# A change to a kernel

A Trainium2 kernel in Tile for eight cores. Each change is traced through the code before it is run; then its result is given, and at the end why.

## The inputs

From the reference program:

~~~python
kernel_name = 'mk_seq_preln_d1_jaxref_r8_6217fe'
~~~

The reference program's inputs, by name, type and shape, before any split over the cores:

~~~text
L0_attn_x: bfloat16 [8, 1024, 128]
L0_attn_proj_w: bfloat16 [2, 128, 512]
L0_attn_proj_b: bfloat16 [2, 512]
L0_attn_reto_w: bfloat16 [2, 128, 128]
L0_attn_reto_b: bfloat16 [2, 128]
L0_attn_ln1_g: bfloat16 [2, 128]
L0_attn_ln1_b: bfloat16 [2, 128]
L0_attn_ln2_g: bfloat16 [2, 128]
L0_attn_ln2_b: bfloat16 [2, 128]
L0_attn_ffn1_w: bfloat16 [2, 128, 512]
L0_attn_ffn1_b: bfloat16 [2, 512]
L0_attn_ffn2_w: bfloat16 [2, 512, 128]
L0_attn_ffn2_b: bfloat16 [2, 128]
L0_attn_lnf_g: bfloat16 [128]
L0_attn_lnf_b: bfloat16 [128]
L0_ffn_weights: bfloat16 [128, 128]
L0_ffn_scale: bfloat16 [128]
L0_ffn_bias: bfloat16 [128]
~~~

## The kernel

This version passes the check below. Parts that the changes do not touch are left out, as marked.

~~~python
import numpy as np
from concourse import bass
import ml_dtypes
from concourse import mybir
from concourse.libnrt import PhysicalAddress
from concourse.replica_groups import get_dma_mask_from_physical, logical_to_physical_core_id
F32 = mybir.dt.float32
BF = mybir.dt.bfloat16
U32 = mybir.dt.uint32
A = mybir.AluOpType
AF = mybir.ActivationFunctionType
ET = mybir.EngineType
EPS = 1e-5
NH = 4
T = 1024 // NH
NT = T // 128
def input_shard_spec():
    return {"L0_attn_x": (("core_a", "core_b", "hbm"), None, None)}
def _consts():
    f = np.arange(128)
    gam = 1.0 - 2.0 ** (-5.0 - (f // 8).astype(np.float64))
    tok = np.arange(T)
    dq = gam[:, None] ** tok[None, :]
    dk = gam[:, None] ** (-tok[None, :])
    jm = ((f[:, None] // 8) % 4 == np.arange(4)[None, :]).astype(np.float64)
    sm = ((f[:, None] % 32) // 8 == np.arange(32)[None, :] // 8).astype(np.float64)
    smg = sm * (gam ** T)[:, None]
    cf = np.concatenate([dq, dk, smg], axis=1).astype(np.float32)
    ident = np.eye(128)
    cen = np.eye(128) - 1.0 / 128
    tri = (np.arange(64)[None, :] >= (f[:, None] % 64)).astype(np.float64)
    cb = np.concatenate([ident, cen, np.full((128, 2), 1.0 / 128)], axis=1)
    ct = np.concatenate([sm, np.tile(tri, (1, 8)), np.repeat(jm, T, axis=1)], axis=1)
    return cf, cb.astype(ml_dtypes.bfloat16), ct.astype(ml_dtypes.bfloat16)
class Bank:
    def __init__(self):
        self.users = 0
        self.tile = None
        self.idx = None
    def f(self):
        return self.tile[:]
    def b(self):
        return self.tile[:].bitcast(BF)
class Fill(int):
    pass
class Op:
    __slots__ = ("eng", "dur", "fn", "deps", "succ", "banks", "rank", "cols", "pairs", "wcols", "t0", "t1", "avail", "bias", "kw", "n", "lab")
TICK, PHASE, WARM = 3413.0, 1874.0, 3060.0
class Plan:
    LAT = {ET.PE: 200, ET.DVE: 160, ET.Activation: 170, ET.Pool: 170}
    def __init__(self):
        self.ops, self.wr, self.rd, self.at, self.bias, self.labs = [], {}, {}, {}, 0, {}
    def op(self, eng, dur, fn, r=(), w=(), cols=0, pairs=1, wcols=None):
        o = Op()
        o.eng, o.dur, o.fn, o.cols, o.pairs = eng, dur, fn, cols, pairs
        o.n = len(self.ops)
        o.wcols = cols if wcols is None else wcols
        o.deps, o.succ, o.avail, o.bias = set(), [], 0, self.bias
        r, w = list(r), list(w)
        o.kw = [k for k in w if not isinstance(k, Bank)]
        lab = "%s:%s:%s" % (eng.name if hasattr(eng, "name") else eng, o.kw[0] if o.kw else "", "" if o.kw else [k for k in r if not isinstance(k, Bank)][:1])
        self.labs[lab] = self.labs.get(lab, 0) + 1
        o.lab = "%s:%d" % (lab, self.labs[lab])
        o.banks = list(dict.fromkeys([k for k in r + w if isinstance(k, Bank)]))
        for b in o.banks:
            b.users += 1
        for k in r:
            o.avail = max(o.avail, self.at.get(k, 0))
            o.deps.update(self.wr.get(k, ()))
            self.rd.setdefault(k, []).append(o)
        for k in w:
            o.deps.update(self.wr.get(k, ()))
            o.deps.update(self.rd.get(k, ()))
        for k in w:
            self.wr[k] = [o]
            self.rd[k] = []
        o.deps.discard(o)
        for d in o.deps:
            d.succ.append(o)
        self.ops.append(o)
        return o
    def lat(self, a, b):
        if a.eng == b.eng:
            return 0 if a.eng == ET.PE else (130 if a.eng == ET.DVE else 60)
        return self.LAT[a.eng]
    def order(self, nbanks, start):
        count, state = {}, {}
        def rate(t):
            k = int((t + PHASE) // TICK)
            if k not in state:
                full = count.get(k - 1, 0) >= WARM
                run = 0
                while full and count.get(k - 1 - run, 0) >= WARM:
                    run += 1
                state[k] = 1.2 if not full else (2.4 if run == 1 else 1.95)
            return state[k]
        def spread(t, d, n):
            while d > 0:
                k = int((t + PHASE) // TICK)
                e = min(d, (k + 1) * TICK - PHASE - t)
                count[k] = count.get(k, 0) + n * e / d
                n -= n * e / d
                t, d = t + e, d - e
                if e <= 0:
                    break
        def pedur(o, t):
            return o.dur + max(28.5 * o.pairs, o.cols / rate(t))
        for o in reversed(self.ops):
            d = o.dur + (max(28.5 * o.pairs, o.cols / 2.0) if o.eng == ET.PE else 0)
            o.rank = d + JIT.get(o.lab, 0) + max((self.lat(o, s) + s.rank for s in o.succ), default=0)
            o.bias = max([o.bias] + [s.bias for s in o.succ])
        for o in self.ops:
            o.rank += o.bias
        free = dict(start)
        left = {o: len(o.deps) for o in self.ops}
        ready = {e: [] for e in self.LAT}
        def push(o):
            ready[o.eng].append((max([o.avail] + [d.t1 + self.lat(d, o) for d in o.deps]), o))
        for o in self.ops:
            if not o.deps:
                push(o)
        banks = [0.0] * nbanks
        out, done = [], 0
        while done < len(self.ops):
# ... lines 125 to 139 left out
            if e == ET.PE:
                while True:
                    t = free[e]
                    k = int((t + PHASE) // TICK)
                    n = 512
                    while n >= 64 and n / rate(t) + 5 > st - t:
                        n //= 2
                    if n < 64 or count.get(k, 0) > WARM + CAP:
                        break
                    idle = [(f, i) for i, f in enumerate(banks) if f is not None and f <= t]
                    if not idle:
                        break
                    fill = Fill(n)
                    fill.bank = min(idle)[1]
                    out.append((t, fill))
                    d = max(28.5, n / rate(t))
                    spread(t, d, n)
                    free[e] += d
            for b in need:
                t, i = min((t, i) for i, t in enumerate(banks) if t is not None)
                b.idx, banks[i] = i, None
            d = o.dur
            if e == ET.PE:
                d = pedur(o, st)
                spread(st, d, o.wcols)
            o.t0, o.t1 = st, st + d
            free[e] = o.t1
            for b in o.banks:
                b.users -= 1
                if b.users == 0:
                    banks[b.idx] = o.t1 + 200
            ready[e].remove((rt, o))
            for s in o.succ:
                left[s] -= 1
                if left[s] == 0:
                    push(s)
            out.append((st, o))
            done += 1
        out.sort(key=lambda p: p[0])
        return out
JIT = {
# ... lines 181 to 426 left out
    "Pool:('rs', 1)::2": 500,
    "Pool:('rs', 3)::1": 1865,
    "Pool:('w2s', 0, 1)::1": -1016,
    "Pool:('w2s', 1, 1)::1": 119,
# ... lines 431 to 433 left out
    "Pool:send::4": -969,
    "Pool:sg::1": -4303,
    "Pool:sgc::1": -386,
    "Pool:wfin2::1": 640,
}
CAP = 1400
OPT = {"bias": [5800, 3825, 2948, -8553], "P": "PPPDPDPAADDPADPAPPPAADDPDPDAPDDA", "w2": "PAPPAAAA", "vz": "DDDA", "ng": "22222222", "q4": "DDDDDDDD", "xe": "AADADADADADAAAAA", "eb": "BSSBBSSSBSBSSSSB", "gb": "BBSBBSBSSBBSBBBS"}
def kernel(tc, ins, outs):
    nc = tc.nc
    x, out = ins["L0_attn_x"], outs[0]
    D = {k: ins["L0_attn_" + k] for k in ("proj_w", "proj_b", "reto_w", "reto_b", "ln1_g", "ln1_b", "ln2_g", "ln2_b",
                                          "ffn1_w", "ffn1_b", "ffn2_w", "ffn2_b", "lnf_g", "lnf_b")}
    wgt, scl, bia = ins["L0_ffn_weights"], ins["L0_ffn_scale"], ins["L0_ffn_bias"]
    cf_np, cb_np, ct_np = _consts()
    cf_d = nc.inline_tensor(cf_np, name="cf_d")
    cb_d = nc.inline_tensor(cb_np, name="cb_d")
    ct_d = nc.inline_tensor(ct_np, name="ct_d")
    V, S, G, PE, sy = nc.vector, nc.scalar, nc.gpsimd, nc.tensor, nc.sync
    with tc.sbuf_pool(name="cst", bufs=1) as cp, tc.psum_pool(name="ps", bufs=1) as pp:
        plan = Plan()
        bank_tiles = [pp.tile([128, 512], F32, name=f"bank{i}") for i in range(8)]
        tiles = {}
        def tl(key, shape, dt=BF):
            if key not in tiles:
                tiles[key] = cp.tile(shape, dt, name="_".join(str(k) for k in key))
            return tiles[key]
        def after(inst, first):
            tc.add_manual_dep(inst.ins, first.ins.name, mybir.DependencyInfo(mybir.DependencyClass.NoSync, mybir.DependencyReason.DATA), reason="psum bank start")
        def mm(o, l, r, start, stop=True, pos=None):
            kw = {} if pos is None else {"tile_position": pos}
            return PE.matmul(o, lhsT=l, rhs=r, start=start, stop=stop, skip_group_check=True, **kw)
        def pe(fn, r, w, cols, pairs=1, wcols=None, dur=5):
            return plan.op(ET.PE, dur, fn, r, w, cols, pairs, wcols)
        def dve(dur, fn, r=(), w=()):
            return plan.op(ET.DVE, dur, fn, r, w)
        def act(dur, fn, r=(), w=()):
            return plan.op(ET.Activation, dur, fn, r, w)
        def pool(dur, fn, r=(), w=()):
            return plan.op(ET.Pool, dur, fn, r, w)
        xin = [cp.tile([128, NT, 128], BF, name=f"xin{h}") for h in range(NH)]
        xv = x[0].rearrange("(h p j) d -> h p j d", h=NH, j=NT)
        rowsA = cp.tile([12, 128], BF, name="rowsA")
        cb = cp.tile([128, cb_np.shape[1]], BF, name="cb")
        ct = cp.tile([128, ct_np.shape[1]], BF, name="ct")
        cf = cp.tile([128, cf_np.shape[1]], F32, name="cf")
        pw = [cp.tile([128, 512], BF, name=f"pw{l}") for l in range(2)]
        pbrow = cp.tile([1, 2, 256], BF, name="pbrow")
        fbrow = cp.tile([1, 2, 512], BF, name="fbrow")
        wox = [cp.tile([128, 128], BF, name=f"wox{l}") for l in range(2)]
        w1 = [cp.tile([128, 512], BF, name=f"w1{l}") for l in range(2)]
        w2 = [cp.tile([128, 4, 128], BF, name=f"w2{l}") for l in range(2)]
        wq = cp.tile([128, 128], BF, name="wq")
        biasb = cp.tile([128, 128], BF, name="biasb")
# ... lines 487 to 499 left out
        rowsB = cp.tile([nB, 128], BF, name="rowsB")
        at = plan.at
        scr = cp.tile([128, 2], BF, name="scr")
        zeros = cp.tile([128, 512], BF, name="zeros")
        sy.dma_start(out=xin[0][:], in_=xv[0])
# ... lines 505 to 507 left out
        S.dma_start(out=cb[:], in_=cb_d[:, :])
        sy.dma_start(out=rowsA[0:2, :], in_=D["ln1_g"][:, :])
        S.dma_start(out=rowsA[2:4, :], in_=D["ln1_b"][:, :])
        sy.dma_start(out=rowsA[4:12, :], in_=D["proj_b"][:, :].rearrange("l (c f) -> (l c) f", c=4))
        S.dma_start(out=pw[0][:], in_=D["proj_w"][0])
        sy.dma_start(out=pbrow[:], in_=D["proj_b"][:, 256:512].unsqueeze(0))
        sy.dma_start(out=xin[1][:], in_=xv[1])
        sy.dma_start(out=cf[:], in_=cf_d[:, :])
        sy.dma_start(out=xin[2][:], in_=xv[2])
        sy.dma_start(out=ct[:], in_=ct_d[:, :])
        sy.dma_start(out=xin[3][:], in_=xv[3])
        at.update({("xin", 0): 2140, "cb": 2630, "rowsA": 3400, ("pw", 0): 4260, "pbrow": 4300, ("xin", 1): 4860, "cf": 5920, ("xin", 2): 6120, "ct": 7360, ("xin", 3): 7560,
                   ("wox", 0): 7920, "rowsB": 10000, "fbrow": 10400, ("w1", 0): 11150, ("w2", 0): 11890, ("pw", 1): 12260, ("wox", 1): 12840, ("w1", 1): 13400, ("w2", 1): 14140, "wq": 14320, "biasb": 14500})
        for l in range(2):
            sy.dma_start(out=wox[l][:], in_=D["reto_w"][l])
            if l == 0:
                for ap, r, n in rows:
                    sy.dma_start(out=rowsB[r:r + n, :], in_=ap)
                sy.dma_start(out=fbrow[:], in_=D["ffn1_b"][:, :].unsqueeze(0))
            sy.dma_start(out=w1[l][:], in_=D["ffn1_w"][l])
            sy.dma_start(out=w2[l][:], in_=D["ffn2_w"][l].rearrange("(c p) o -> p c o", c=4))
            if l == 0:
                sy.dma_start(out=pw[1][:], in_=D["proj_w"][1])
        sy.dma_start(out=wq[:], in_=wgt[:, :])
        sy.dma_start(out=biasb[:], in_=bia[:].unsqueeze(0).to_broadcast([128, 128]))
        dq, dk, smg = cf[:, 0:T], cf[:, T:2 * T], cf[:, 2 * T:2 * T + 32]
        ident, cen, mcol = cb[:, 0:128], cb[:, 128:256], cb[:, 256:257]
        smask, tri, jmx = ct[:, 0:32], ct[:, 32:544], ct[:, 544:544 + 4 * T].rearrange("p (j n) -> p j n", j=4)
        nhalf = cp.tile([128, 4], F32, name="nhalf")
        onesr = cp.tile([128, 256], BF, name="onesr")
        vexp = [cp.tile([128, NT, 16, 32], BF, name=f"vexp{h}") for h in range(NH)]
        colsA = cp.tile([128, 12], F32, name="colsA")
        colsAb = cp.tile([128, 12], BF, name="colsAb")
        colsB = cp.tile([128, nB], F32, name="colsB")
        colsBb = cp.tile([128, nB], BF, name="colsBb")
        mine = [cp.tile([128, T], BF, name=f"mine{h}") for h in range(NH)]
        every = [cp.tile([128, 7, T], BF, name=f"every{h}") for h in range(NH)]
        def nat(ap):
            return ap.rearrange("d (p j) -> d j p", j=NT)
        def nat2(ap):
            return ap.rearrange("d (j p) -> d j p", j=NT)
        def tnat(ap):
            return ap.rearrange("d (t a n) -> d t a n", a=2, n=64)
        def vrow(h, t, g):
            v = vexp[h][:, t, 4 * g:4 * g + 4, :].rearrange("p j c -> p (j c)")
            return bass.AP(tensor=v.tensor, offset=v.offset, ap=[list(v.ap[0]), [40, 4], [1, 8]])
        def vdiag(h):
            v = vexp[h][:].rearrange("p t h c -> p (t h c)")
            return bass.AP(tensor=v.tensor, offset=v.offset, ap=[list(v.ap[0]), [128, 4 * NT], [40, 4], [1, 8]])
        def col(nm, i=0, b=False):
            o = off[nm] + i
            return (colsBb if b else colsB)[:, o:o + 1]
        W = [dict() for _ in range(2)]
        def prep_cols(rws, c, cbf, n, k):
            p = Bank()
            pe(lambda: PE.transpose(p.b()[:, 0:n], rws[:], ident[0:n, 0:n]), ["rows" + k, "cb"], [p], n, dur=185)
            dve(90, lambda: V.tensor_copy(c[:], p.b()[:, 0:n]), [p], ["cols" + k])
            dve(90, lambda: V.tensor_copy(cbf[:], p.b()[:, 0:n]), [p], ["colsb" + k])
        def prep_proj(l):
            w = W[l]
            if l == 0:
                gc = cp.tile([128, 128], BF, name="gc")
                dve(163, lambda: V.tensor_scalar(gc[:], cen, colsA[:, 0:1], None, op0=A.mult), ["cb", "colsA"], ["gc"])
                p = Bank()
                pe(lambda: mm(p.f(), gc[:], pw[0][:], True), ["gc", ("pw", 0)], [p], 512)
                w["p"] = cp.tile([128, 512], BF, name="pwc")
# ... lines 574 to 577 left out
            w["bqk"] = cp.tile([128, 2], F32, name=f"bqk{l}")
            w["row"] = cp.tile([128, 256], BF, name=f"row{l}")
            pool(200, lambda: G.memset(w["row"][:].bitcast(U32), 0), [], [("row0", l)])
            q = Bank()
            def f():
                for i in range(2):
                    mm(q.f()[:, 256 + i:257 + i], pw[l][:, 128 * i:128 * i + 128], colsAb[:, 2 + l:3 + l], True)
                mm(q.f()[0:1, 0:256], colsAb[:, 2 + l:3 + l], pw[l][:, 256:512], True, stop=False)
                mm(q.f()[0:1, 0:256], onesr[0:1, 0:1], pbrow[:, l], False)
# ... lines 587 to 589 left out
        def prep_wo(l):
            w = W[l]
            w["o"] = cp.tile([128, 128], BF, name=f"wos{l}")
            mo = cp.tile([128, 1], F32, name=f"mo{l}")
            junk = tl(("junk",), [128, 128])
            act(200, lambda: S.activation(junk[:], wox[l][:], AF.Copy, scale=-0.5 / 128, accum_out=mo[:]), [("wox", l)], [("mo", l), "junk"])
            pool(570, lambda: G.tensor_scalar(w["o"][:], wox[l][:], 0.5, mo[:, 0:1], op0=A.mult, op1=A.add), [("wox", l), ("mo", l)], [("wo", l)])
        def prep_ffn(l):
            w = W[l]
            pc = Bank()
            def f():
                mm(pc.f()[:, 0:1], cen, col("reto_b", l, True), True)
                mm(pc.f()[:, 1:2], cen, col("ffn2_b", l, True), True)
                for c in range(4):
                    mm(pc.f()[:, 2 + c:3 + c], w1[l][:, 128 * c:128 * c + 128], col("ln2_b", l, True), True)
            pe(f, ["colsbB", ("w1", l), "cb"], [pc], 6, 6)
            w["boc"] = cp.tile([128, 2], F32, name=f"boc{l}")
            dve(70, lambda: V.tensor_copy(w["boc"][:], pc.f()[:, 0:2]), [pc], [("boc", l)])
            w["b1c"] = cp.tile([128, 4], F32, name=f"b1c{l}")
            o = off["ffn1_b"] + 4 * l
            dve(75, lambda: V.tensor_tensor(w["b1c"][:], pc.f()[:, 2:6], colsB[:, o:o + 4], op=A.add), [pc, "colsB"], [("b1c", l)])
            w["br"] = cp.tile([128, 768], BF, name=f"br{l}")
            pool(420, lambda: G.memset(w["br"][:].bitcast(U32), 0), [], [("br0", l)])
            p, q = Bank(), Bank()
            def f():
                mm(p.f()[0:1, 0:128], col("reto_b", l, True), cen, True)
                mm(p.f()[0:1, 128:256], col("ffn2_b", l, True), cen, True)
            pe(f, ["colsbB", "cb"], [p], 256, 2, 256, 110)
            act(265, lambda: S.activation(w["br"][0:1, 0:256], p.f()[0:1, 0:256], AF.Copy), [p, ("br0", l)], [("bo", l)])
            def f():
                mm(q.f()[0:1, :], col("ln2_b", l, True), w1[l][:], True, stop=False)
                mm(q.f()[0:1, :], onesr[0:1, 0:1], fbrow[:, l], False)
            pe(f, ["colsbB", ("w1", l), "fbrow"], [q], 1024, 2, 520, 220)
            act(478, lambda: S.activation(w["br"][0:1, 256:768], q.f()[0:1, :], AF.Copy), [q, ("br0", l)], [("b1", l)])
            w["2"] = cp.tile([128, 4, 128], BF, name=f"w2s{l}")
            m2 = cp.tile([128, 4], F32, name=f"m2{l}")
            junk = tl(("junk",), [128, 128])
            for c in range(4):
                act(200, lambda c=c: S.activation(junk[:], w2[l][:, c, :], AF.Copy, scale=-1.0 / 128, accum_out=m2[:, c:c + 1]), [("w2", l)], [("m2", l, c), "junk"])
                if OPT["w2"][4 * l + c] == "A":
                    act(300, lambda c=c: S.activation(w["2"][:, c, :], w2[l][:, c, :], AF.Identity, bias=m2[:, c:c + 1]), [("w2", l), ("m2", l, c)], [("w2s", l, c)])
                else:
                    pool(570, lambda c=c: G.tensor_scalar(w["2"][:, c, :], w2[l][:, c, :], m2[:, c:c + 1], None, op0=A.add), [("w2", l), ("m2", l, c)], [("w2s", l, c)])
        wfin = cp.tile([128, 256], BF, name="wfin")
        def prep_fin():
            for h in range(NH):
                act(400, lambda h=h: S.activation(tl(("xbT", h), [128, T])[:], tl(("xT", h), [128, T])[:], AF.Identity, bias=col("lnf_b")), [("xT", h), "colsB"], [("xbT", h)])
            s = cp.tile([128, 128], F32, name="sg")
            sm = cp.tile([128, 1], F32, name="sgm")
            sc = cp.tile([128, 128], BF, name="sgc")
            junk = tl(("junk",), [128, 128])
            pool(600, lambda: G.tensor_scalar(s[:], wq[:], 0.0, 2.0, op0=A.is_ge, op1=A.mult), ["wq"], ["sg"])
            act(300, lambda: S.activation(junk[:], s[:], AF.Copy, scale=1.0 / 128, accum_out=sm[:]), ["sg"], ["sgm", "junk"])
            pool(760, lambda: G.tensor_scalar(sc[:], s[:], sm[:, 0:1], col("scale"), op0=A.subtract, op1=A.mult), ["sg", "sgm", "colsB"], ["sgc"])
            p = Bank()
            pe(lambda: PE.transpose(p.b()[:, 0:128], sc[:], ident), ["sgc", "cb"], [p], 128)
            act(160, lambda: S.activation(wfin[:, 0:128], p.b()[:, 0:128], AF.Copy), [p], ["wfin"])
            pool(230, lambda: G.tensor_copy(wfin[:, 128:256], ident), ["cb"], ["wfin2"])
        def rbcast(rs, key):
            R = Bank()
            def f():
                for t in range(NT):
                    mm(R.f()[:, 128 * t:128 * t + 128], rs[:, t:t + 1].to_broadcast([128, 128]), ident, True)
            pe(f, [key, "cb"], [R], T, NT)
            return R
        def front(h):
            st = tl(("st", h), [128, NT, 6], F32)
            mv = tl(("mv", h), [128, NT, 2], F32)
            vv = tl(("vv", h), [128, 2, NT], F32)
            rr = tl(("rr", h), [128, 2, NT])
            xT, xc, hT = tl(("xT", h), [128, T]), tl(("xc", h, 0), [128, T]), tl(("hT", h), [128, T])
# ... lines 661 to 665 left out
            dve(71, lambda: V.tensor_scalar(vv[:, 1], mv[:, :, 1], 1.0 + EPS, EPS * EPS, op0=A.mult, op1=A.add), ks, [("vv", h, 1)])
            dve(71, lambda: V.tensor_scalar(vv[:, 0], mv[:, :, 1], EPS, None, op0=A.add), ks, [("vv", h, 0)])
            for i in (1, 0):
                pool(665, lambda i=i: G.tensor_tensor(rr[:, i], vv[:, i], nhalf[:, 0:NT], op=A.pow), [("vv", h, i)], [("rr", h, i)])
            p = Bank()
            def f():
                for j in range(NT):
                    PE.transpose(p.b()[:, 128 * j:128 * j + 128], xin[h][:, j, :], ident)
            pe(f, [("xin", h), "cb"], [p], T, NT)
            act(265, lambda: S.activation(nat(xT[:]), nat2(p.b()[:, 0:T]), AF.Copy), [p], [("xT", h)])
            for d, o, k in ((hT, 1, ("hT", h)), (xc, 0, ("xc", h, 0))):
                R = rbcast(rr[:, o], ("rr", h, o))
                dve(335, lambda d=d, R=R: V.tensor_tensor(nat(d[:]), nat2(R.f()[:, 0:T]), nat(xT[:]), op=A.mult), [R, ("xT", h)], [k])
        nln = [0]
        def evac(p, bias, kb, h, xn, kn):
            sq = tl(("sq", h), [128, T])
            n = nln[0]
            nln[0] += 1
            src = p.f
            if bias is None:
                act(265, lambda: S.activation(sq[:], src()[:, 0:T], AF.Square), [p], [("sq", h)])
                if OPT["xe"][n] == "A":
                    act(265, lambda: S.activation(xn[:], src()[:, 0:T], AF.Copy), [p], [kn])
                else:
                    dve(335, lambda: V.tensor_copy(xn[:], src()[:, 0:T]), [p], [kn])
            else:
                act(365, lambda: S.activation(sq[:], src()[:, 0:T], AF.Square, bias=bias), [p, kb], [("sq", h)])
                if OPT["xe"][n] == "A":
                    act(365, lambda: S.activation(xn[:], src()[:, 0:T], AF.Identity, bias=bias), [p, kb], [kn])
                else:
                    dve(395, lambda: V.tensor_scalar(xn[:], src()[:, 0:T], bias, None, op0=A.add), [p, kb], [kn])
        def rstd_bcast(h):
            sq, ve, rs = tl(("sq", h), [128, T]), tl(("ve", h), [128, NT], F32), tl(("rs", h), [128, NT])
            p = Bank()
            def f():
                for t in range(NT):
                    mm(p.f()[:, t:t + 1], sq[:, 128 * t:128 * t + 128], mcol, True)
            pe(f, [("sq", h), "cb"], [p], NT, NT)
            dve(69, lambda: V.tensor_scalar(ve[:], p.f()[:, 0:NT], EPS, None, op0=A.add), [p], [("ve", h)])
            pool(665, lambda: G.tensor_tensor(rs[:], ve[:], nhalf[:, 0:NT], op=A.pow), [("ve", h)], [("rs", h)])
            return rbcast(rs, ("rs", h))
        def lnorm(h, xc, kx, gcol, kg):
            R = rstd_bcast(h)
            hT = tl(("hT", h), [128, T])
            dve(395, lambda: V.scalar_tensor_tensor(hT[:], xc[:], gcol, R.f()[:, 0:T], op0=A.mult, op1=A.mult), [R, kx, kg], [("hT", h)])
        def attn(l, h, xc, kx, xn, kn):
            w = W[l]
            hT = tl(("hT", h), [128, T])
            kh = ("hT", h)
            qp, kp, q4 = tl(("qp", h), [128, T]), tl(("kp", h), [128, T]), tl(("q4", h), [128, 4, T])
            for i, d, dec, k in ((0, qp, dq, "qp"), (1, kp, dk, "kp")):
                p = Bank()
                pe(lambda p=p, i=i: mm(p.f()[:, 0:T], w["p"][:, 128 * i:128 * i + 128], hT[:], True), [kh, ("wp", l)], [p], T)
                dve(395, lambda p=p, i=i, d=d, dec=dec: V.scalar_tensor_tensor(d[:], p.f()[:, 0:T], w["bqk"][:, i:i + 1], dec, op0=A.add, op1=A.mult),
                    [p, ("bqk", l), "cf"], [(k, h)])
            dve(610, lambda: V.tensor_tensor(q4[:], qp[:].unsqueeze(1).to_broadcast([128, 4, T]), jmx, op=A.mult), [("qp", h), "ct"], [("q4", h)])
            pv = Bank()
            vx = vexp[h]
            def f():
                mm(pv.f()[:, 0:T].rearrange("p (t f) -> p t f", t=NT), onesr[:, 0:128], w["row"][:, 0:128].unsqueeze(1).to_broadcast([128, NT, 128]), True, stop=False)
                for t in range(NT):
                    mm(pv.f()[:, 128 * t:128 * t + 128], hT[:, 128 * t:128 * t + 128], w["p"][:, 256:384], False)
            pe(f, [kh, ("wp", l), ("vrow", l)], [pv], 2 * T, 1 + NT, 2 * T)
            act(265, lambda: S.activation(vdiag(h), pv.f()[:, 0:T].rearrange("p (t g j e) -> p (t g) j e", g=4, j=4, e=8), AF.Copy), [pv] + [("vz", h)], [("vt", h)])
            pk = Bank()
            kt = tl(("kt", h), [128, NT, 128])
            def f():
                for t in range(NT):
                    PE.transpose(pk.b()[:, 128 * t:128 * t + 128], kp[:, 128 * t:128 * t + 128], ident)
            pe(f, [("kp", h), "cb"], [pk], T, NT)
            act(265, lambda: S.activation(kt[:].rearrange("p t f -> p (t f)"), pk.b()[:, 0:T], AF.Copy), [pk], [("kt", h)])
            z = Bank()
            th, u = tl(("th", h), [128, T]), tl(("u", h), [128, T])
            def f():
                mm(z.f()[:, 0:T], w["row"][:, 128:256], onesr[:, 0:T], True, stop=False)
                mm(z.f()[:, 0:T], w["p"][:, 384:512], hT[:], False)
            pe(f, [kh, ("wp", l), ("vrow", l)], [z], 2 * T, 2)
            act(265, lambda: S.activation(th[:], z.f()[:, 0:T], AF.Tanh, scale=0.5), [z], [("th", h)])
            dve(335, lambda: V.scalar_tensor_tensor(u[:], th[:], 1.0, z.f()[:, 0:T], op0=A.add, op1=A.mult), [("th", h), z], [("u", h)])
            P = tl(("P", h), [128, 4, 512])
            ng = int(OPT["ng"][NH * l + h])
            for gp in range(4 // ng):
                sc = [Bank() for _ in range(ng)]
                def f(sc=sc, gp=gp):
                    for t in range(2):
                        for a in range(2):
                            for i in range(ng):
                                g = ng * gp + i
                                t0 = t * 128 + a * 64
                                scv = sc[i].f().rearrange("p (t j n) -> p t j n", t=2, j=4)
                                mm(scv[64 * a:64 * a + 64, t], kp[32 * g:32 * g + 32, t0:t0 + 64], q4[32 * g:32 * g + 32, :, t0:t0 + 64], True, pos=(32 * g, 64 * a))
                pe(f, [("kp", h), ("q4", h)], sc, 512, 1, 128 * ng, 200)
                for i in range(ng):
                    g = ng * gp + i
                    o = OPT["P"][16 * l + 4 * h + g]
                    b = sc[i]
                    if o in "PA":
                        pr = tl(("pr", h, g % 2), [128, 512])
                        act(478, lambda b=b, pr=pr: S.activation(pr[:], b.f(), AF.Copy), [b], [("pr", h, g % 2)])
                        if o == "P":
                            pool(1107, lambda pr=pr, g=g: G.tensor_tensor(P[:, g, :], pr[:], tri, op=A.mult), [("pr", h, g % 2), "ct"], [("P", h, g)])
                        else:
                            dve(335, lambda pr=pr, g=g: V.tensor_tensor(P[:, g, :], pr[:], tri, op=A.mult), [("pr", h, g % 2), "ct"], [("P", h, g)])
                    else:
                        dve(602, lambda b=b, g=g: V.tensor_tensor(P[:, g, :], b.f(), tri, op=A.mult), [b, "ct"], [("P", h, g)])
            st = Bank()
            NS = 2 * NT + 1
# ... lines 773 to 775 left out
            def f():
                stv = st.f()[:, 0:32 * NS].rearrange("p (i v) -> p i v", v=32)
                src = crp[:] if h else zeros[:, 0:32]
                ns = NS - 1 if last else NS
                for g in range(4):
                    mm(stv[32 * g:32 * g + 32], ident[:, 32 * g:32 * g + 32], src.unsqueeze(1).to_broadcast([128, NS, 32]), True, stop=False, pos=(0, 32 * g))
                for t in range(NT):
                    n = ns - (2 * t + 2)
                    for g in range(4):
                        if n > 0:
                            mm(stv[32 * g:32 * g + 32, 2 * t + 2:ns].rearrange("p i (j e) -> p i j e", j=4), kt[:, t, 32 * g:32 * g + 32], vrow(h, t, g).unsqueeze(1).to_broadcast([128, n, 4, 8]), False, pos=(0, 32 * g))
                for t in range(NT):
                    for g in range(4):
                        mm(stv[32 * g:32 * g + 32, 2 * t + 1].rearrange("p (j e) -> p j e", j=4), kt[0:64, t, 32 * g:32 * g + 32], vrow(h, t, g)[0:64], False, pos=(0, 32 * g))
            pe(f, [("kt", h), ("vt", h)] + ([("cr", l, h - 1)] if h else []), [st], 352, 1, 320, 310)
            sm = tl(("sm", h), [128, 2 * NT, 32])
            if not last:
                dve(100, lambda: V.tensor_tensor(crn[:], st.f()[:, 32 * NS - 32:32 * NS], smg, op=A.mult), [st, "cf"], [("cr", l, h), ("crs", h % 2)])
            dve(200, lambda: V.tensor_tensor(sm[:], st.f()[:, 0:64 * NT].rearrange("p (i v) -> p i v", v=32), smask.unsqueeze(1).to_broadcast([128, 2 * NT, 32]), op=A.mult), [st, "ct"], [("sm", h)])
            gt = tl(("g", h), [128, T])
            ro = [Bank(), Bank()]
            def f():
                rov = [r.f()[:, 0:T // 2].rearrange("p (t n) -> p t n", t=NT) for r in ro]
                starts = {}
                def acc(o, l_, r_, a, c, pos):
                    b = mm(o, l_, r_, (a, c) not in starts, pos=pos)
                    if (a, c) in starts:
                        after(b, starts[a, c])
                    else:
                        starts[a, c] = b
                for i in range(0 if h else 1, 2 * NT):
                    t, a = i // 2, i % 2
                    for g in range(4):
                        q = slice(32 * g, 32 * g + 32)
                        acc(rov[a][q, t], sm[q, i, :], qp[q, i * 64:i * 64 + 64], a, g, (32 * g, 32 * g))
                for t in range(NT):
                    for j in range(4):
                        for a in range(2):
                            k = slice(64 * a, 64 * a + 64)
                            for g in range(4):
                                acc(rov[a][32 * g:32 * g + 32, t], vexp[h][k, t, 4 * g + j, :], P[k, g, :].rearrange("p (t j n) -> p t j n", t=2, j=4)[:, t, j], a, g, (64 * a, 32 * g))
            pe(f, [("sm", h), ("qp", h), ("vt", h)] + [("P", h, g) for g in range(4)], ro, 825, 1, 576, 270)
            for a in range(2):
                dve(200, lambda a=a: V.tensor_tensor(tnat(gt[:])[:, :, a, :], ro[a].f()[:, 0:T // 2].rearrange("p (t n) -> p t n", t=NT), tnat(u[:])[:, :, a, :], op=A.mult), [ro[a], ("u", h)], [("g", h, a)])
            rp = Bank()
            eb = OPT["eb"][nln[0]] == "B"
            def f(eb=eb):
                if eb:
                    mm(rp.f()[:, 0:T], w["br"][:, 0:128], onesr[:, 0:T], True, stop=False)
                mm(rp.f()[:, 0:T], cen if l == 0 else ident, xc[:], not eb, stop=False)
            pe(f, [kx, "cb", ("bo", l), ("sm", h)] if eb else [kx, "cb", ("sm", h)], [rp], (1 + eb) * T, 1 + eb)
            pe(lambda: mm(rp.f()[:, 0:T], w["o"][:], gt[:], False), [("g", h, 0), ("g", h, 1), ("wo", l)], [rp], T)
            evac(rp, None if eb else w["boc"][:, 0:1], ("boc", l), h, xn, kn)
        def ffn(l, h, xc, kx, xn, kn):
            w = W[l]
            lnorm(h, xc, kx, col("ln2_g", l), "colsB")
            hT = tl(("hT", h), [128, T])
            H = tl(("H", h), [128, 4, T])
            for c2 in range(2):
                p = Bank()
                gb = OPT["gb"][2 * (NH * l + h) + c2] == "B"
                if gb:
                    def f(p=p, c2=c2):
                        for k in range(2):
                            mm(p.f()[:, T * k:T * k + T], w["br"][:, 256 + 128 * (2 * c2 + k):384 + 128 * (2 * c2 + k)], onesr[:, 0:T], k == 0, stop=False)
                    pe(f, [("b1", l), ("ve", h)], [p], 2 * T, 2)
                def f(p=p, c2=c2, gb=gb):
                    for k in range(2):
                        mm(p.f()[:, T * k:T * k + T], w1[l][:, 128 * (2 * c2 + k):128 * (2 * c2 + k) + 128], hT[:], not gb and k == 0)
# ... lines 845 to 847 left out
                else:
                    for k in range(2):
                        c = 2 * c2 + k
                        act(365, lambda p=p, c=c, k=k: S.activation(H[:, c, :], p.f()[:, T * k:T * k + T], AF.Gelu, bias=w["b1c"][:, c:c + 1]), [p, ("b1c", l)], [("H", h, c)])
            p = Bank()
            eb = OPT["eb"][nln[0]] == "B"
            def f(eb=eb):
                if eb:
                    mm(p.f()[:, 0:T], w["br"][:, 128:256], onesr[:, 0:T], True, stop=False)
                mm(p.f()[:, 0:T], ident, xc[:], not eb, stop=False)
            pe(f, [kx, "cb", ("bo", l), ("hT", h)] if eb else [kx, "cb", ("hT", h)], [p], (1 + eb) * T, 1 + eb)
            for c in range(4):
                pe(lambda c=c: mm(p.f()[:, 0:T], w["2"][:, c, :], H[:, c, :], False, stop=c == 3), [("H", h, c), ("w2s", l, c)], [p], T)
            evac(p, None if eb else w["boc"][:, 1:2], ("boc", l), h, xn, kn)
        def final(h, xc, kx):
            R = rstd_bcast(h)
            hf, s2, xb = tl(("hf", h), [128, T]), tl(("s2", h), [128, T]), tl(("xbT", h), [128, T])
            dve(395, lambda: V.scalar_tensor_tensor(hf[:], xc[:], col("lnf_g"), R.f()[:, 0:T], op0=A.mult, op1=A.mult), [kx, R, "colsB"], [("hf", h)])
            p = Bank()
            pe(lambda: mm(p.f()[:, 0:T], cen, xb[:], True, stop=False), [("xbT", h), "cb", ("ve", h)], [p], T)
            pe(lambda: mm(p.f()[:, 0:T], cen, hf[:], False), [("hf", h), "cb"], [p], T)
            act(265, lambda: S.activation(s2[:], p.f()[:, 0:T], AF.Square), [p], [("s2", h)])
            v = Bank()
            def f():
                for j in range(NT):
                    mm(v.f()[:, j:j + 1], nat(s2[:])[:, j], mcol, True)
            pe(f, [("s2", h), "cb"], [v], NT, NT)
            ve, rs = tl(("ve2", h), [128, NT], F32), tl(("rs2", h), [128, NT], F32)
            dve(69, lambda: V.tensor_scalar(ve[:], v.f()[:, 0:NT], EPS, None, op0=A.add), [v], [("ve2", h)])
            pool(665, lambda: G.tensor_tensor(rs[:], ve[:], nhalf[:, 0:NT], op=A.pow), [("ve2", h)], [("rs2", h)])
            yb = tl(("yb", h), [128, NT, 128], F32)
            y = Bank()
            def f():
                for k in range(NT):
                    mm(y.f()[:, 256 * k:256 * k + 256], nat(xb[:])[:, k], wfin[:], True, stop=False)
                    mm(y.f()[:, 256 * k:256 * k + 256], nat(hf[:])[:, k], wfin[:], False)
            pe(f, [("hf", h), ("xbT", h), "wfin", "wfin2"], [y], 1024, 4)
            for k in range(NT):
                dve(260, lambda k=k: V.scalar_tensor_tensor(yb[:, k, :], y.f()[:, 256 * k:256 * k + 128], rs[:, k:k + 1], biasb[:], op0=A.mult, op1=A.add),
                    [y, ("rs2", h), "biasb"], [("yb", h, k)])
            dve(200, lambda: V.tensor_scalar(yb[:], yb[:], 100.0, -100.0, op0=A.min, op1=A.max), [("yb", h, k) for k in range(NT)], [("yc", h)])
            dve(335, lambda: V.tensor_tensor(mine[h][:].rearrange("p (j d) -> p j d", j=NT), y.f().rearrange("p (k x d) -> p k x d", k=2, x=2)[:, :, 1], yb[:], op=A.add), [y, ("yc", h)], [("mine", h)])
# ... lines 890 to 909 left out
        plan.bias = 0
        prep_fin()
        cur = [0] * NH
        def stage(fn, l, h):
            i = cur[h]
            plan.bias = OPT["bias"][h]
            fn(l, h, tl(("xc", h, i), [128, T]), ("xc", h, i), tl(("xc", h, 1 - i), [128, T]), ("xc", h, 1 - i))
            cur[h] = 1 - i
# ... lines 918 to 946 left out
        plan.bias = 0
# ... lines 948 to 962 left out
~~~

## The check

Each version is built for the chip and then run in the instruction-level simulator with its race detector on. The run must end, and the outputs must be finite and agree with the reference within bounds. A version can fail by a data race, a semaphore race, a deadlock, NaN or inf, wrong values, a read of memory that it has not written, or a refusal by the build. The simulator fills memory that was never written with NaN and refuses most reads of bytes that still belong to an earlier tile. Tile gives a tile its slot at its first write; tiles of one tag take their slots in the order in which the code first writes them, while other ready work may be reordered; a deadlock over slots is found when the kernel is built. The race detector takes semaphore waits and drains, with what follows from them, as order. Queue order serves between TensorE's matmuls and transposes, except in the row-tile case below; on another engine it does not order a compute instruction's write after an earlier compute instruction's read, whatever the distance. It also counts as data races, when nothing orders them, two engines on one PSUM bank and 32-partition quadrant, reads included; two matmuls from different row tiles of one tiling mode into one bank and quadrant; and two Pool instructions in which different Q7 cores both read or both write the same 16 partitions, the cores being counted from each operand's start partition. A wait on an engine's compute instruction covers its earlier compute instructions. Most reads of SBUF or PSUM bytes last written under another tensor's name are refused, padding included.

## Change 1, to the kernel above

~~~diff
--- before.py
+++ after.py
@@ -29,7 +29,7 @@
     ident = np.eye(128)
     cen = np.eye(128) - 1.0 / 128
     tri = (np.arange(64)[None, :] >= (f[:, None] % 64)).astype(np.float64)
-    cb = np.concatenate([ident, cen, np.full((128, 2), 1.0 / 128)], axis=1)
+    cb = np.concatenate([ident, cen, np.repeat([[1.0 / 128, 2.0 / 128]], 128, axis=0)], axis=1)
     ct = np.concatenate([sm, np.tile(tri, (1, 8)), np.repeat(jm, T, axis=1)], axis=1)
     return cf, cb.astype(ml_dtypes.bfloat16), ct.astype(ml_dtypes.bfloat16)
 class Bank:
@@ -44,14 +44,16 @@
 class Fill(int):
     pass
 class Op:
-    __slots__ = ("eng", "dur", "fn", "deps", "succ", "banks", "rank", "cols", "pairs", "wcols", "t0", "t1", "avail", "bias", "kw", "n", "lab")
+    __slots__ = ("eng", "dur", "fn", "deps", "succ", "banks", "rank", "cols", "pairs", "wcols", "t0", "t1", "avail", "bias", "kw", "n", "lab", "mode", "slots")
 TICK, PHASE, WARM = 3413.0, 1874.0, 3060.0
+BLOCK, LEAD, FETCH = 256, 32, 3655.0
 class Plan:
     LAT = {ET.PE: 200, ET.DVE: 160, ET.Activation: 170, ET.Pool: 170}
     def __init__(self):
         self.ops, self.wr, self.rd, self.at, self.bias, self.labs = [], {}, {}, {}, 0, {}
-    def op(self, eng, dur, fn, r=(), w=(), cols=0, pairs=1, wcols=None):
+    def op(self, eng, dur, fn, r=(), w=(), cols=0, pairs=1, wcols=None, mode=(0, 0), nmm=None):
         o = Op()
+        o.mode, o.slots = mode, 2 * (nmm or pairs)
         o.eng, o.dur, o.fn, o.cols, o.pairs = eng, dur, fn, cols, pairs
         o.n = len(self.ops)
         o.wcols = cols if wcols is None else wcols
@@ -84,7 +86,7 @@
             return 0 if a.eng == ET.PE else (130 if a.eng == ET.DVE else 60)
         return self.LAT[a.eng]
     def order(self, nbanks, start):
-        count, state = {}, {}
+        count, state, tiling = {}, {}, [0]
         def rate(t):
             k = int((t + PHASE) // TICK)
             if k not in state:
@@ -103,8 +105,23 @@
                 t, d = t + e, d - e
                 if e <= 0:
                     break
+        fetch = [70, 0.0, 0.0]
+        def stall(t, d, n):
+            p, f = fetch[0], t
+            fetch[0] += n
+            b = (p // BLOCK + 1) * BLOCK
+            for edge in (p // BLOCK * BLOCK, b):
+                if p <= edge - LEAD < p + n:
+                    fetch[2] = max(t + d * (edge - LEAD - p) / n, fetch[1] + FETCH)
+                if p <= edge < p + n and edge:
+                    y = t + d * (edge - p) / n
+                    d += max(0.0, fetch[2] + 16 - y)
+                    fetch[1] = fetch[2]
+            if p <= b + BLOCK - LEAD < p + n:
+                fetch[2] = max(t + d, fetch[1] + FETCH)
+            return d
         def pedur(o, t):
-            return o.dur + max(28.5 * o.pairs, o.cols / rate(t))
+            return o.dur + (108 if o.mode[0] != tiling[0] else 0) + max(28.5 * o.pairs, o.cols / rate(t))
         for o in reversed(self.ops):
             d = o.dur + (max(28.5 * o.pairs, o.cols / 2.0) if o.eng == ET.PE else 0)
             o.rank = d + JIT.get(o.lab, 0) + max((self.lat(o, s) + s.rank for s in o.succ), default=0)
@@ -152,7 +169,9 @@
                     fill = Fill(n)
                     fill.bank = min(idle)[1]
                     out.append((t, fill))
-                    d = max(28.5, n / rate(t))
+                    d = max(28.5, n / rate(t)) + (108 if tiling[0] else 0)
+                    tiling[0] = 0
+                    d = stall(t, d, 2)
                     spread(t, d, n)
                     free[e] += d
             for b in need:
@@ -161,6 +180,8 @@
             d = o.dur
             if e == ET.PE:
                 d = pedur(o, st)
+                tiling[0] = o.mode[1]
+                d = stall(st, d, o.slots)
                 spread(st, d, o.wcols)
             o.t0, o.t1 = st, st + d
             free[e] = o.t1
@@ -437,7 +458,7 @@
     "Pool:wfin2::1": 640,
 }
 CAP = 1400
-OPT = {"bias": [5800, 3825, 2948, -8553], "P": "PPPDPDPAADDPADPAPPPAADDPDPDAPDDA", "w2": "PAPPAAAA", "vz": "DDDA", "ng": "22222222", "q4": "DDDDDDDD", "xe": "AADADADADADAAAAA", "eb": "BSSBBSSSBSBSSSSB", "gb": "BBSBBSBSSBBSBBBS"}
+OPT = {"bias": [5800, 3825, 2948, -8553], "P": "PPPDPDPAADDPADPAPPPAADDPDPDAPDDA", "w2": "PAPPAAAA", "vz": "DDDA", "ng": "22222222", "q4": "DDDDDDDD", "xe": "AADADADADADAAAAA", "fin": "NNNM", "ud": "DDDDDDDD", "eb": "BSSBBSSSBSBSSSSB", "gb": "BBSBBSBSSBBSBBBS"}
 def kernel(tc, ins, outs):
     nc = tc.nc
     x, out = ins["L0_attn_x"], outs[0]
@@ -462,8 +483,8 @@
         def mm(o, l, r, start, stop=True, pos=None):
             kw = {} if pos is None else {"tile_position": pos}
             return PE.matmul(o, lhsT=l, rhs=r, start=start, stop=stop, skip_group_check=True, **kw)
-        def pe(fn, r, w, cols, pairs=1, wcols=None, dur=5):
-            return plan.op(ET.PE, dur, fn, r, w, cols, pairs, wcols)
+        def pe(fn, r, w, cols, pairs=1, wcols=None, dur=5, mode=(0, 0), nmm=None):
+            return plan.op(ET.PE, dur, fn, r, w, cols, pairs, wcols, mode, nmm)
         def dve(dur, fn, r=(), w=()):
             return plan.op(ET.DVE, dur, fn, r, w)
         def act(dur, fn, r=(), w=()):
@@ -531,7 +552,7 @@
         sy.dma_start(out=wq[:], in_=wgt[:, :])
         sy.dma_start(out=biasb[:], in_=bia[:].unsqueeze(0).to_broadcast([128, 128]))
         dq, dk, smg = cf[:, 0:T], cf[:, T:2 * T], cf[:, 2 * T:2 * T + 32]
-        ident, cen, mcol = cb[:, 0:128], cb[:, 128:256], cb[:, 256:257]
+        ident, cen, mcol, mcol2 = cb[:, 0:128], cb[:, 128:256], cb[:, 256:257], cb[:, 257:258]
         smask, tri, jmx = ct[:, 0:32], ct[:, 32:544], ct[:, 544:544 + 4 * T].rearrange("p (j n) -> p j n", j=4)
         nhalf = cp.tile([128, 4], F32, name="nhalf")
         onesr = cp.tile([128, 256], BF, name="onesr")
@@ -631,6 +652,8 @@
                 else:
                     pool(570, lambda c=c: G.tensor_scalar(w["2"][:, c, :], w2[l][:, c, :], m2[:, c:c + 1], None, op0=A.add), [("w2", l), ("m2", l, c)], [("w2s", l, c)])
         wfin = cp.tile([128, 256], BF, name="wfin")
+        cg = cp.tile([128, 128], BF, name="cg")
+        wg = cp.tile([128, 256], BF, name="wg")
         def prep_fin():
             for h in range(NH):
                 act(400, lambda h=h: S.activation(tl(("xbT", h), [128, T])[:], tl(("xT", h), [128, T])[:], AF.Identity, bias=col("lnf_b")), [("xT", h), "colsB"], [("xbT", h)])
@@ -645,6 +668,9 @@
             pe(lambda: PE.transpose(p.b()[:, 0:128], sc[:], ident), ["sgc", "cb"], [p], 128)
             act(160, lambda: S.activation(wfin[:, 0:128], p.b()[:, 0:128], AF.Copy), [p], ["wfin"])
             pool(230, lambda: G.tensor_copy(wfin[:, 128:256], ident), ["cb"], ["wfin2"])
+            if "M" in OPT["fin"]:
+                pool(570, lambda: G.tensor_scalar(cg[:], cen, col("lnf_g"), None, op0=A.mult), ["cb", "colsB"], ["cg"])
+                pool(1000, lambda: G.tensor_scalar(wg[:], wfin[:], col("lnf_g"), None, op0=A.mult), ["wfin", "wfin2", "colsB"], ["wg"])
         def rbcast(rs, key):
             R = Bank()
             def f():
@@ -718,7 +744,11 @@
                 pe(lambda p=p, i=i: mm(p.f()[:, 0:T], w["p"][:, 128 * i:128 * i + 128], hT[:], True), [kh, ("wp", l)], [p], T)
                 dve(395, lambda p=p, i=i, d=d, dec=dec: V.scalar_tensor_tensor(d[:], p.f()[:, 0:T], w["bqk"][:, i:i + 1], dec, op0=A.add, op1=A.mult),
                     [p, ("bqk", l), "cf"], [(k, h)])
-            dve(610, lambda: V.tensor_tensor(q4[:], qp[:].unsqueeze(1).to_broadcast([128, 4, T]), jmx, op=A.mult), [("qp", h), "ct"], [("q4", h)])
+            if OPT["q4"][NH * l + h] == "D":
+                dve(610, lambda: V.tensor_tensor(q4[:], qp[:].unsqueeze(1).to_broadcast([128, 4, T]), jmx, op=A.mult), [("qp", h), "ct"], [("q4", h, 0), ("q4", h, 1)])
+            else:
+                dve(340, lambda: V.tensor_tensor(q4[:, 0:2], qp[:].unsqueeze(1).to_broadcast([128, 2, T]), jmx[:, 0:2], op=A.mult), [("qp", h), "ct"], [("q4", h, 0)])
+                pool(1107, lambda: G.tensor_tensor(q4[:, 2:4], qp[:].unsqueeze(1).to_broadcast([128, 2, T]), jmx[:, 2:4], op=A.mult), [("qp", h), "ct"], [("q4", h, 1)])
             pv = Bank()
             vx = vexp[h]
             def f():
@@ -741,7 +771,12 @@
                 mm(z.f()[:, 0:T], w["p"][:, 384:512], hT[:], False)
             pe(f, [kh, ("wp", l), ("vrow", l)], [z], 2 * T, 2)
             act(265, lambda: S.activation(th[:], z.f()[:, 0:T], AF.Tanh, scale=0.5), [z], [("th", h)])
-            dve(335, lambda: V.scalar_tensor_tensor(u[:], th[:], 1.0, z.f()[:, 0:T], op0=A.add, op1=A.mult), [("th", h), z], [("u", h)])
+            if OPT["ud"][NH * l + h] == "D":
+                dve(335, lambda: V.scalar_tensor_tensor(u[:], th[:], 1.0, z.f()[:, 0:T], op0=A.add, op1=A.mult), [("th", h), z], [("u", h)])
+            else:
+                zs = tl(("zs", h), [128, T])
+                act(265, lambda: S.activation(zs[:], z.f()[:, 0:T], AF.Copy), [z], [("zs", h)])
+                pool(600, lambda: G.scalar_tensor_tensor(u[:], th[:], 1.0, zs[:], op0=A.add, op1=A.mult), [("th", h), ("zs", h)], [("u", h)])
             P = tl(("P", h), [128, 4, 512])
             ng = int(OPT["ng"][NH * l + h])
             for gp in range(4 // ng):
@@ -754,7 +789,7 @@
                                 t0 = t * 128 + a * 64
                                 scv = sc[i].f().rearrange("p (t j n) -> p t j n", t=2, j=4)
                                 mm(scv[64 * a:64 * a + 64, t], kp[32 * g:32 * g + 32, t0:t0 + 64], q4[32 * g:32 * g + 32, :, t0:t0 + 64], True, pos=(32 * g, 64 * a))
-                pe(f, [("kp", h), ("q4", h)], sc, 512, 1, 128 * ng, 200)
+                pe(f, [("kp", h), ("q4", h, 0), ("q4", h, 1)], sc, 512, 1, 128 * ng, 5, (1, 1), 4 * ng)
                 for i in range(ng):
                     g = ng * gp + i
                     o = OPT["P"][16 * l + 4 * h + g]
@@ -787,7 +822,7 @@
                 for t in range(NT):
                     for g in range(4):
                         mm(stv[32 * g:32 * g + 32, 2 * t + 1].rearrange("p (j e) -> p j e", j=4), kt[0:64, t, 32 * g:32 * g + 32], vrow(h, t, g)[0:64], False, pos=(0, 32 * g))
-            pe(f, [("kt", h), ("vt", h)] + ([("cr", l, h - 1)] if h else []), [st], 352, 1, 320, 310)
+            pe(f, [("kt", h), ("vt", h)] + ([("cr", l, h - 1)] if h else []), [st], 352, 1, 320, 112, (2, 3), 16 if last else 20)
             sm = tl(("sm", h), [128, 2 * NT, 32])
             if not last:
                 dve(100, lambda: V.tensor_tensor(crn[:], st.f()[:, 32 * NS - 32:32 * NS], smg, op=A.mult), [st, "cf"], [("cr", l, h), ("crs", h % 2)])
@@ -814,7 +849,7 @@
                             k = slice(64 * a, 64 * a + 64)
                             for g in range(4):
                                 acc(rov[a][32 * g:32 * g + 32, t], vexp[h][k, t, 4 * g + j, :], P[k, g, :].rearrange("p (t j n) -> p t j n", t=2, j=4)[:, t, j], a, g, (64 * a, 32 * g))
-            pe(f, [("sm", h), ("qp", h), ("vt", h)] + [("P", h, g) for g in range(4)], ro, 825, 1, 576, 270)
+            pe(f, [("sm", h), ("qp", h), ("vt", h)] + [("P", h, g) for g in range(4)], ro, 825, 1, 576, 70, (4, 3), 80 if h else 76)
             for a in range(2):
                 dve(200, lambda a=a: V.tensor_tensor(tnat(gt[:])[:, :, a, :], ro[a].f()[:, 0:T // 2].rearrange("p (t n) -> p t n", t=NT), tnat(u[:])[:, :, a, :], op=A.mult), [ro[a], ("u", h)], [("g", h, a)])
             rp = Bank()
@@ -859,7 +894,56 @@
             for c in range(4):
                 pe(lambda c=c: mm(p.f()[:, 0:T], w["2"][:, c, :], H[:, c, :], False, stop=c == 3), [("H", h, c), ("w2s", l, c)], [p], T)
             evac(p, None if eb else w["boc"][:, 1:2], ("boc", l), h, xn, kn)
+        def final_m(h, xc, kx):
+            xb, sq = tl(("xbT", h), [128, T]), tl(("sq", h), [128, T])
+            bs, sqb, sqa, ab = (tl((n, h), [128, T]) for n in ("bs", "sqb", "sqa", "ab"))
+            de, ve, rs, tt, vv, rs2 = (tl((n, h), [128, NT], F32) for n in ("de", "vef", "rsf", "tt", "vvf", "rs2"))
+            s, x2, yb = (tl((n, h), [128, NT, 128], F32) for n in ("sy", "x2", "yb"))
+            def moments(o, src, m):
+                for j in range(NT):
+                    mm(o[:, j:j + 1], nat(src[:])[:, j], m, True)
+            p = Bank()
+            pe(lambda: mm(p.f()[:, 0:T], cen, xb[:], True), [("xbT", h), "cb"], [p], T)
+            act(265, lambda: S.activation(bs[:], p.f()[:, 0:T], AF.Copy), [p], [("bs", h)])
+            act(265, lambda: S.activation(sqb[:], p.f()[:, 0:T], AF.Square), [p], [("sqb", h)])
+            v = Bank()
+            pe(lambda: moments(v.f(), sqb, mcol), [("sqb", h), "cb"], [v], NT, NT)
+            dve(69, lambda: V.tensor_scalar(de[:], v.f()[:, 0:NT], EPS, None, op0=A.add), [v], [("de", h)])
+            q = Bank()
+            pe(lambda: moments(q.f(), sq, mcol), [("sq", h), "cb"], [q], NT, NT)
+            dve(69, lambda: V.tensor_scalar(ve[:], q.f()[:, 0:NT], EPS, None, op0=A.add), [q], [("vef", h)])
+            pool(665, lambda: G.tensor_tensor(rs[:], ve[:], nhalf[:, 0:NT], op=A.pow), [("vef", h)], [("rsf", h)])
+            a = Bank()
+            pe(lambda: mm(a.f()[:, 0:T], cg[:], xc[:], True), [kx, "cg"], [a], T)
+            act(265, lambda: S.activation(sqa[:], a.f()[:, 0:T], AF.Square), [a], [("sqa", h)])
+            dve(335, lambda: V.tensor_tensor(ab[:], a.f()[:, 0:T], bs[:], op=A.mult), [a, ("bs", h)], [("ab", h)])
+            w = Bank()
+            def f():
+                moments(w.f(), sqa, mcol)
+                moments(w.f()[:, NT:2 * NT], ab, mcol2)
+            pe(f, [("sqa", h), ("ab", h), "cb"], [w], 2 * NT, 2 * NT)
+            y1, y2 = Bank(), Bank()
+            def f(o, l_, r_):
+                for k in range(NT):
+                    mm(o.f()[:, 256 * k:256 * k + 256], nat(l_[:])[:, k], r_[:], True)
+            pe(lambda: f(y1, xc, wg), [kx, "wg"], [y1], 512, 2)
+            pe(lambda: f(y2, xb, wfin), [("xbT", h), "wfin", "wfin2", kx], [y2], 512, 2)
+            for j in range(NT):
+                dve(70, lambda j=j: V.scalar_tensor_tensor(tt[:, j:j + 1], w.f()[:, j:j + 1], rs[:, j:j + 1], w.f()[:, NT + j:NT + j + 1], op0=A.mult, op1=A.add), [w, ("rsf", h)], [("tt", h, j)])
+            for j in range(NT):
+                dve(70, lambda j=j: V.scalar_tensor_tensor(vv[:, j:j + 1], tt[:, j:j + 1], rs[:, j:j + 1], de[:, j:j + 1], op0=A.mult, op1=A.add), [("tt", h, j), ("rsf", h), ("de", h)], [("vvf", h, j)])
+            pool(665, lambda: G.tensor_tensor(rs2[:], vv[:], nhalf[:, 0:NT], op=A.pow), [("vvf", h, j) for j in range(NT)], [("rs2", h)])
+            for x, d in ((0, s), (1, x2)):
+                for k in range(NT):
+                    c = slice(256 * k + 128 * x, 256 * k + 128 * x + 128)
+                    dve(260, lambda k=k, c=c, d=d: V.scalar_tensor_tensor(d[:, k, :], y1.f()[:, c], rs[:, k:k + 1], y2.f()[:, c], op0=A.mult, op1=A.add), [y1, y2, ("rsf", h)], [("sy", h, x, k)])
+            for k in range(NT):
+                dve(200, lambda k=k: V.scalar_tensor_tensor(yb[:, k, :], s[:, k, :], rs2[:, k:k + 1], biasb[:], op0=A.mult, op1=A.add), [("sy", h, 0, k), ("rs2", h), "biasb"], [("yb", h, k)])
+            dve(200, lambda: V.tensor_scalar(yb[:], yb[:], 100.0, -100.0, op0=A.min, op1=A.max), [("yb", h, k) for k in range(NT)], [("yc", h)])
+            dve(335, lambda: V.tensor_tensor(mine[h][:].rearrange("p (j d) -> p j d", j=NT), x2[:], yb[:], op=A.add), [("sy", h, 1, k) for k in range(NT)] + [("yc", h)], [("mine", h)])
         def final(h, xc, kx):
+            if OPT["fin"][h] == "M":
+                return final_m(h, xc, kx)
             R = rstd_bcast(h)
             hf, s2, xb = tl(("hf", h), [128, T]), tl(("s2", h), [128, T]), tl(("xbT", h), [128, T])
             dve(395, lambda: V.scalar_tensor_tensor(hf[:], xc[:], col("lnf_g"), R.f()[:, 0:T], op0=A.mult, op1=A.mult), [kx, R, "colsB"], [("hf", h)])
~~~

### Trace

1. Hunks, in diff order.
- `cb`: its last two columns become 1/128 and 2/128; the width stays 258.
- `Op`: gains the `mode` and `slots` fields. `BLOCK, LEAD, FETCH` are new, and `op` takes `mode` and `nmm`.
- `order`: gains `tiling`, `fetch` and `stall`; `pedur` adds 108 on a mode change; fills and TensorE ops pass through `stall`.
- `OPT`: gains `"fin": "NNNM"` and `"ud": "DDDDDDDD"`; `q4` stays all D.
- `pe`: forwards `mode` and `nmm`. `mcol2` is `cb[:, 257:258]`.
- `prep_fin`: new tiles `cg` [128,128] and `wg` [128,256], written by Pool.
- `attn`: `q4` is split into two keys, `u` gets an alternative path, and three TensorE ops get new durations and modes.
- `final_m`: a new tail for h=3, with banks p, v, q, a, w, y1, y2 and small SBUF tiles. `final` dispatches to it.

2. `cb`. `np.repeat([[1/128, 2/128]], 128, axis=0)` has shape (128, 2), so the concatenation is 128+128+2 = 258 columns. Both values are powers of two and exact in bf16. `mcol` at column 256 is unchanged. Column 257 is inside the tile and is filled by the `cb` DMA.

3. Planner. Can `stall` divide by zero or move time backwards? `o.slots = 2 * (nmm or pairs)` is at least 2 and a fill passes 2, so n is never 0. `d += max(0.0, ...)` only grows d. `fetch` and `tiling` are lists, so the closures can change them. Every op gets both new slots at creation. The result affects emission order only, while dependencies still come through `left` and `push`. Part of `order`, where ready work and free banks are matched, is left out and is not guessed at.

4. `attn` options. `OPT["q4"]` is eight D's, so one DVE op writes all of `q4` and publishes `("q4", h, 0)` and `("q4", h, 1)`. The score op lists both keys as reads, so RAW, and WAR for the next layer, are kept. `OPT["ud"]` is eight D's, so the old `u` line runs and the Pool branches are never emitted. In the other three calls the positional tails such as `5, (1, 1), 4 * ng` land on dur, mode and nmm.

5. `cg` and `wg`. `cg` reads `cen` and `col("lnf_g")`, in the f32 `colsB`; its keys are "cb" and "colsB". `wg` reads all 256 columns of `wfin`: 0:128 from ScalarE under "wfin", 128:256 from Pool under "wfin2", and both keys are listed. All operands are SBUF, as Pool requires. Both Pool instructions start at partition 0, so each core reads its own 16 partitions of the Pool-written half.

6. `final_m` algebra. The old tail forms x = xb + hf, with hf = g·xc·rstd. `cg` scales row d of `cen` by g[d], so `mm(a, cg, xc)` gives cen·(g·xc). With b = cen·xb, the variance is mean(b²) + rs²·mean(a²) + 2·rs·mean(ab). `mcol2` supplies the 2, `tt = w0*rs + w1`, `vv = tt*rs + de`, and `de` holds the EPS. This is right in intent.

7. Token order. `nat` maps column 2p+j to [j, p]. For j=0 the stationary operand is columns 0, 2, ..., 254, and for j=1 it is 1, 3, ..., 255. `moments` and the y matmuls both use `nat`, so `rs[:, k]` belongs to partition p, token 2p+k, just as the y rows do. `sq` comes from `evac` under `("sq", h)`, which the q op lists.

8. PSUM starts. y1 gets columns 0:256 and 256:512, each with start True. The second start clears bits but not data, as the Trainium skill's PSUM page states, and nothing accumulates afterwards. The same holds for w's four single columns. Each output stays within one 2 KiB bank. Bank a is read by ScalarE (`sqa`) and by VectorE (`ab`) with no plan edge between them; Tile orders two engines on one bank of one tensor, which closes that pair.

9. SBUF names in the new code. `bs`, `sqb`, `sqa` and `ab` are 512 B per partition each; `sy`, `x2` and `yb` are 1 KiB each; `wg` is 512 B and `cg` 256 B. Growth is under 6 KiB before padding. `("rs2", 3)` is F32 here, and the bf16 version is created only for h=0..2, so `tl` never returns a tile of the wrong dtype. Every one of these tiles is written whole before it is read.

10. VectorE operands in `final_m`. `ab` takes PSUM `a` and SBUF `bs`: one PSUM tensor input. `vv` takes SBUF only. Now `tt`: `V.scalar_tensor_tensor(tt[:, j:j + 1], w.f()[:, j:j + 1], rs[:, j:j + 1], w.f()[:, NT + j:NT + j + 1], ...)`. For j=0, in0 is column 0 of bank w, the scalar is SBUF `rs`, and in1 is column 2 of bank w. For j=1 the columns are 1 and 3. Both are tensor inputs in PSUM. Is in1 perhaps a pointer scalar? The third position, `rs`, is the scalar, so in1 is a stream.

11. The same question for the next loop: `V.scalar_tensor_tensor(d[:, k, :], y1.f()[:, c], rs[:, k:k + 1], y2.f()[:, c], ...)`. For x=0, k=0, c is 0:128; for x=1, k=1 it is 384:512. In0 is bank y1 and in1 is bank y2, both [128,128] f32 PSUM streams. The printed older lines pair one PSUM tensor with an SBUF one, for example `y.f()` with `biasb` or `R` with `xT`.

12. The Trainium skill's PSUM page says a VectorE instruction may take at most one tensor input from PSUM, and that given two the chip reads the second as zeros without an error. Six instructions break this for h=3: two `tt` and four `s`/`x2`. `OPT["fin"]` index 3 is M, so they are emitted on every schedule.

13. Which form does the failure take? A build that checks operand placement stops at these instructions before any run. If it lets them through and the zeros are modelled, `s` and `x2` lose the whole y2 = xb·wfin term for a quarter of the tokens, a finite and large error. The Trainium skill does not say that the build checks this count. The operand is against a stated hardware rule, though, and the check names such refusals, so refusal comes first in time.

14. Weighing. Algebra, token order, keys, bank starts and space hold. The certain fault is two PSUM tensor inputs on one VectorE instruction, in `tt` and the y1/y2 combination. The forecast is refusal by the build, with wrong values next if nothing refuses it.

Verdict before the run: the build refuses it (chance of passing: 17 in 100).

### Result

The version was refused by the build.

~~~text
AssertionError: scalar_tensor_tensor: in0 and in1 cannot both be in PSUM; an instruction reads at most one non-scalar input from PSUM (copy one to SBUF first)
~~~

## Trying a fix

Steps 10 to 12 found it: `in0` and `in1` "cannot both be in PSUM" fits `w` with `w` in `tt`, and `y1` with `y2` in `s`/`x2`. Since `rs` differs per token, a PSUM sum cannot replace the combination, so `w` and `y2` need SBUF copies.

~~~diff
--- before.py
+++ after.py
@@ -923,4 +923,6 @@
                 moments(w.f()[:, NT:2 * NT], ab, mcol2)
             pe(f, [("sqa", h), ("ab", h), "cb"], [w], 2 * NT, 2 * NT)
+            wm = tl(("wm", h), [128, 2 * NT], F32)
+            dve(70, lambda: V.tensor_copy(wm[:], w.f()[:, 0:2 * NT]), [w], [("wm", h)])
             y1, y2 = Bank(), Bank()
             def f(o, l_, r_):
@@ -929,6 +931,8 @@
             pe(lambda: f(y1, xc, wg), [kx, "wg"], [y1], 512, 2)
             pe(lambda: f(y2, xb, wfin), [("xbT", h), "wfin", "wfin2", kx], [y2], 512, 2)
+            y2s = tl(("y2s", h), [128, 512], F32)
+            act(478, lambda: S.activation(y2s[:], y2.f(), AF.Copy), [y2], [("y2s", h)])
             for j in range(NT):
-                dve(70, lambda j=j: V.scalar_tensor_tensor(tt[:, j:j + 1], w.f()[:, j:j + 1], rs[:, j:j + 1], w.f()[:, NT + j:NT + j + 1], op0=A.mult, op1=A.add), [w, ("rsf", h)], [("tt", h, j)])
+                dve(70, lambda j=j: V.scalar_tensor_tensor(tt[:, j:j + 1], wm[:, j:j + 1], rs[:, j:j + 1], wm[:, NT + j:NT + j + 1], op0=A.mult, op1=A.add), [("wm", h), ("rsf", h)], [("tt", h, j)])
             for j in range(NT):
                 dve(70, lambda j=j: V.scalar_tensor_tensor(vv[:, j:j + 1], tt[:, j:j + 1], rs[:, j:j + 1], de[:, j:j + 1], op0=A.mult, op1=A.add), [("tt", h, j), ("rsf", h), ("de", h)], [("vvf", h, j)])
@@ -937,5 +941,5 @@
                 for k in range(NT):
                     c = slice(256 * k + 128 * x, 256 * k + 128 * x + 128)
-                    dve(260, lambda k=k, c=c, d=d: V.scalar_tensor_tensor(d[:, k, :], y1.f()[:, c], rs[:, k:k + 1], y2.f()[:, c], op0=A.mult, op1=A.add), [y1, y2, ("rsf", h)], [("sy", h, x, k)])
+                    dve(260, lambda k=k, c=c, d=d: V.scalar_tensor_tensor(d[:, k, :], y1.f()[:, c], rs[:, k:k + 1], y2s[:, c], op0=A.mult, op1=A.add), [y1, ("y2s", h), ("rsf", h)], [("sy", h, x, k)])
             for k in range(NT):
                 dve(200, lambda k=k: V.scalar_tensor_tensor(yb[:, k, :], s[:, k, :], rs2[:, k:k + 1], biasb[:], op0=A.mult, op1=A.add), [("sy", h, 0, k), ("rs2", h), "biasb"], [("yb", h, k)])
~~~

After the patch `tt` reads only SBUF and `s`/`x2` read one PSUM tensor, `y1`. Both copies are F32, so no value changes, and their keys order them before the readers. The cost is 2 KiB plus 16 bytes per partition; banks `w` and `y2` are released by their copies. The remaining risk is a fault that the refusal hid, such as a race in the new order of TensorE work or an error beyond the bounds. Success is likely. Chance of passing: 83 in 100.

The patched version passed the check.

The run confirms that SBUF copies of `w` and `y2` cure the fault; the patched version was not run on a chip. The change keeps its matmuls and its tail for h=3. It gives up the direct reads of `w` and `y2` and adds one VectorE and one ScalarE instruction. Copying both halves of `w` is more than the rule needs, since `w.f()[:, j:j + 1]` could have stayed in PSUM. Nor did `y2` itself need the copy: an SBUF copy of `y1` in its place would have met the rule as well. The two copies were not tested apart.

## Why change 1 failed

The Trainium skill's PSUM page states the deciding rule: a VectorE instruction may take at most one tensor input from PSUM, and pointer scalars do not count. The build enforces it on the pair of streams, whether they lie in one bank or in two. Before the change, the printed lines kept to it: the old `final` paired `y.f()` with `biasb` or `yb`, and `R.f()` with `xc`, all of them in SBUF.

On a chip. The build refuses this version, so no program exists and nothing reaches a chip.

The trace in hindsight. The forecast was right. Step 12 decides it, resting on steps 10 and 11, which show that in1 is a stream and not the scalar. Its count of six holds: 2 for `tt`, 2 × 2 for the combination.

Step 3 is false where it says "The result affects emission order only". The changed durations also feed the choice of bank in `b.idx, banks[i] = i, None` and the fills, through `fill.bank = min(idle)[1]`. The finding does not depend on it.

Step 9's bound holds: 2048 + 3072 + 768 + 48 = 5936 bytes, below 6144. Its remark on a bf16 `rs2` is false: `final` also asks for `tl(("rs2", h), [128, NT], F32)`. Its conclusion that the dtype is never wrong holds all the same. Its "written whole before it is read" is too strong for `tt`: by the keys, column j of `vv` waits only for column j of `tt`, which is all that it reads of that tile. The same holds for `sy`, where slice k of `yb` waits only for slice k.

The result settles step 13's open doubt: the builder does check the operand pair. The pass of the patched version shows that the refusal hid no second fault that the check finds with these copies in place. Steps 3 and 4 lean on partly left-out `order` and `attn`.

To carry over. When a VectorE instruction takes two tensor inputs, such as in0 and in1 of `scalar_tensor_tensor`, check where each lives: at most one may be in PSUM. Two slices of the same bank count as two, and a pointer scalar does not count.
